# Loading the first activation group in two transfers so the layernorm statistics can start earlier

A Trainium2 kernel in raw Bass, reviewed for correctness before it was run.

## The reference

~~~python
import numpy as np
import jax
import jax.numpy as jnp
def _softmax(x, axis=-1):
    return jax.nn.softmax(x, axis=axis)
def _gelu(x):
    return jax.nn.gelu(x, approximate=True)
def _silu(x):
    return jax.nn.silu(x)
def _sigmoid(x):
    return jax.nn.sigmoid(x)
def _layernorm(x, axis=-1, eps=1e-05):
    m = jnp.mean(x, axis=axis, keepdims=True)
    v = jnp.var(x, axis=axis, keepdims=True)
    return (x - m) / jnp.sqrt(v + eps)
def _scatter_add(tgt, idx, src, axis=0):
    return tgt.at[idx].add(src)
def _segment_sum(src, seg, n):
    return jax.ops.segment_sum(src, seg, n)
kernel_name = 'mk_macaron_d1_jaxref_r8_368061'
def setup_inputs(seed: int=0):
    np.random.seed(seed)
    _w = jnp.asarray
    def _L0_attn_setup():
        import jax, jax.numpy as jnp
        import numpy as np
        B, T, D = (8, 512, 128)
        def log_g(x):
            return jnp.where(x >= 0, jnp.log(jnp.maximum(x, 0) + 0.5), -jax.nn.softplus(-x))
        key = jax.random.key(seed)
        kx, kf, ki, kh = jax.random.split(key, 4)
        s = 1.0 / np.sqrt(D).astype(np.float32)
        return {'x': jax.random.normal(kx, (B, T, D), dtype=jnp.float32), 'Wf': jax.random.normal(kf, (D, D), dtype=jnp.float32) * s, 'Wi': jax.random.normal(ki, (D, D), dtype=jnp.float32) * s, 'Wh': jax.random.normal(kh, (D, D), dtype=jnp.float32) * s}
    _L0_attn_in = _L0_attn_setup()
    def _L0_ffn_setup():
        import jax, jax.numpy as jnp
        import numpy as np
        EPS = 1e-08
        def _ternary_linear(x, w):
            alpha = jnp.mean(jnp.abs(w))
            w_t = jnp.sign(w) * (jnp.abs(w) > 0.5 * alpha).astype(w.dtype)
            w_q = w + jax.lax.stop_gradient(w_t - w)
            d = x.shape[-1]
            rms = jnp.sqrt(jnp.sum(x * x, axis=-1, keepdims=True)) / jnp.sqrt(jnp.asarray(d, x.dtype))
            x_norm = x / (rms + EPS)
            return jnp.einsum('bsd,fd->bsf', x_norm, w_q)
        key = jax.random.key(seed)
        k1, k2, k3 = jax.random.split(key, 3)
        d_model, d_ff = (128, 512)
        B, S = (4, 512)
        x = jax.random.normal(k1, (B, S, d_model), dtype=jnp.float32)
        w_up = jax.random.normal(k2, (d_ff, d_model), dtype=jnp.float32) * 0.02
        w_down = jax.random.normal(k3, (d_model, d_ff), dtype=jnp.float32) * 0.02
        return {'x': x, 'w_up': w_up, 'w_down': w_down}
    _L0_ffn_in = _L0_ffn_setup()
    _d = {'L0_attn_x': _L0_attn_in['x'], 'L0_attn_Wf': _L0_attn_in['Wf'], 'L0_attn_Wi': _L0_attn_in['Wi'], 'L0_attn_Wh': _L0_attn_in['Wh'], 'L0_ffn_w_up': _L0_ffn_in['w_up'], 'L0_ffn_w_down': _L0_ffn_in['w_down']}
    _x0 = _d['L0_attn_x']
    _d['L0_attn_x'] = jax.random.normal(jax.random.fold_in(jax.random.key(seed), 1), (32, 256, 128), dtype=_x0.dtype)
    del _x0
    return _d
def reference(L0_attn_x, L0_attn_Wf, L0_attn_Wi, L0_attn_Wh, L0_ffn_w_up, L0_ffn_w_down):
    def _L0_attn_ref(x, Wf, Wi, Wh):
        import jax, jax.numpy as jnp
        import numpy as np
        B, T, D = (8, 512, 128)
        def log_g(x):
            return jnp.where(x >= 0, jnp.log(jnp.maximum(x, 0) + 0.5), -jax.nn.softplus(-x))
        log_f = jax.nn.log_sigmoid(jnp.einsum('btd,ed->bte', x, Wf))
        log_i = jax.nn.log_sigmoid(jnp.einsum('btd,ed->bte', x, Wi))
        log_tilde_h = log_g(jnp.einsum('btd,ed->bte', x, Wh))
        b, t, d = x.shape
        log_h0 = jnp.full((b, 1, d), jnp.log(jnp.float32(0.5)), dtype=x.dtype)
        log_values = jnp.concatenate([log_h0, log_i + log_tilde_h], axis=1)
        a_star = jnp.concatenate([jnp.zeros((b, 1, d), x.dtype), jnp.cumsum(log_f, axis=1)], axis=1)
        log_h0_plus_b_star = jax.lax.associative_scan(jnp.logaddexp, log_values - a_star, axis=1)
        log_h = a_star + log_h0_plus_b_star
        return jnp.exp(log_h)[:, 1:]
    def _L0_ffn_ref(x, w_up, w_down):
        import jax, jax.numpy as jnp
        import numpy as np
        EPS = 1e-08
        def _ternary_linear(x, w):
            alpha = jnp.mean(jnp.abs(w))
            w_t = jnp.sign(w) * (jnp.abs(w) > 0.5 * alpha).astype(w.dtype)
            w_q = w + jax.lax.stop_gradient(w_t - w)
            d = x.shape[-1]
            rms = jnp.sqrt(jnp.sum(x * x, axis=-1, keepdims=True)) / jnp.sqrt(jnp.asarray(d, x.dtype))
            x_norm = x / (rms + EPS)
            return jnp.einsum('bsd,fd->bsf', x_norm, w_q)
        h = jax.nn.gelu(_ternary_linear(x, w_up), approximate=False)
        return _ternary_linear(h, w_down)
    x = L0_attn_x
    x = x + 0.5 * _L0_ffn_ref(_layernorm(x, axis=-1), L0_ffn_w_up, L0_ffn_w_down)
    x = x + _L0_attn_ref(_layernorm(x, axis=-1), L0_attn_Wf, L0_attn_Wi, L0_attn_Wh)
    x = x + 0.5 * _L0_ffn_ref(_layernorm(x, axis=-1), L0_ffn_w_up, L0_ffn_w_down)
    return x
_drawn_inputs = setup_inputs
def setup_inputs(seed=0):
    import zlib
    import numpy as np
    out = dict(_drawn_inputs(seed))
    spreads = {}
    factors = {}
    for name, (base, spread) in spreads.items():
        noise = np.random.default_rng([zlib.crc32(name.encode()), seed]).standard_normal(out[name].shape)
        drawn = base * np.exp(spread * noise) if base else spread * noise
        out[name] = jnp.asarray(drawn.astype(out[name].dtype))
    for name, factor in factors.items():
        out[name] = (out[name] * factor).astype(out[name].dtype)
    return out
~~~

## The kernel before

This version passed the check below.

Parts that the change does not touch are left out, as marked.

~~~python
from contextlib import ExitStack
import concourse.bass as bass
from concourse import mybir
F32 = mybir.dt.float32
F16 = mybir.dt.float16
BF16 = mybir.dt.bfloat16
ALU = mybir.AluOpType
ACT = mybir.ActivationFunctionType
AXIS = mybir.AxisListType
P = 128
TILES = 4
GT = TILES * P
LN_EPS = 1e-5
RMS_EPS = 1e-8
H_SPLIT = 0.5
XN_SPLIT = 4096.0
POOL_TILES = 2
BY_ACT = 4
HALF = P // 2
OFF_DIAGONAL = -float(2 ** 60)
def build_macaron(nc, x_in, w_f, w_i, w_h, w_up, w_down, x_out):
    batch, seq, d = x_in.shape
# ... lines 23 to 25 left out
    groups = tiles // TILES
    assert d == P and chunks == 4 and GT % seq == 0 and groups % 2 == 0
    x_src = x_in.rearrange("b s d -> (b s) d").rearrange("(n p) d -> p n d", p=P)
    x_dst = x_out.rearrange("b s d -> (b s) d").rearrange("(n p) d -> p n d", p=P)
    with ExitStack() as ctx:
        def sb(name, shape, dt=F32):
            return ctx.enter_context(nc.sbuf_tensor(name, shape, dt))
        def sem(name):
            return ctx.enter_context(nc.semaphore(name))
        X = sb("X", [P, tiles, d])
# ... lines 36 to 55 left out
        shift = [None, sb("shift1", [P, tiles]), sb("shift2", [P, 2 * TILES])]
        rstd1 = sb("rstd1", [P, tiles])
        scale = [sb("scale0", [P, tiles, 2]), None, sb("scale2", [P, tiles, 2])]
        var_eps = sb("var_eps", [P, 2, TILES])
        root = [sb(f"root{l}", [P, 2, TILES, 4]) for l in range(3)]
        den = [sb(f"den{l}", [P, 2, TILES, 2]) for l in range(3)]
        xn = sb("xn", [P, 2, TILES, d])
        xt_hi = sb("xt_hi", [P, 2, GT], F16)
        xt_lo = sb("xt_lo", [P, 2, GT], F16)
        h_hi = sb("h_hi", [P, 2, chunks, GT], F16)
        h_lo = sb("h_lo", [P, 2, chunks, GT], F16)
        square_junk = sb("square_junk", [P, 2, TILES, P], BF16)
        ssq = sb("ssq", [P, 2, TILES])
        rms = sb("rms", [P, 2, TILES])
        rms_den = sb("rms_den", [P, 4, TILES])
        y_scale = sb("y_scale", [P, 4, TILES])
        xt = sb("xt", [P, 2, GT])
        sig_h = sb("sig_h", [P, 2, GT])
        sig_i = sb("sig_i", [P, 2, GT])
        cand = sb("cand", [P, 2, GT])
        inject = sb("inject", [P, 2, GT])
        hidden = sb("hidden", [P, 2, GT])
        T = ctx.enter_context(nc.psum_tensor("T", [P, GT], F32))
        G = ctx.enter_context(nc.psum_tensor("G", [P, TILES, P], F32))
        U01 = ctx.enter_context(nc.psum_tensor("U01", [P, 2, GT], F32))
        U23 = ctx.enter_context(nc.psum_tensor("U23", [P, 2, GT], F32))
        Y = ctx.enter_context(nc.psum_tensor("Y", [P, 2, TILES, d], F32))
        U = [U01, U23]
        Z = [[U01[:, 0, :], U01[:, 1, :], U23[:, 0, :]],
             [U23[:, 1, :], Y[:, 0].rearrange("p t d -> p (t d)"), Y[:, 1].rearrange("p t d -> p (t d)")]]
        O = G
        def z(g):
            if g == 1:
                return [Z[1][0], Z[0][0], Z[0][1]]
            return [Z[0][0], Z[1][1], Z[0][2]] if g == 2 else Z[g % 2]
        LAST = 2 * groups - 1
        scaled = cand[:, 0, :].rearrange("p (t d) -> p t d", d=d)
        def gram_of(F):
            return T[:].rearrange("p (t e) -> p t e", e=P) if F == LAST else G
        def down_tile(F, t):
            return U[t // 2][:, t % 2, 0:d] if F == LAST else Y[:, F % 2, t, :]
        total = [G[:, 0, 0:1], U23[:, 1, 0:1]]
        x_loaded = [sem(f"x_loaded{g}") for g in range(groups)]
        x_stored = sem("x_stored")
        w_up_loaded, w_down_loaded, w_gate_loaded = sem("w_up_loaded"), sem("w_down_loaded"), sem("w_gate_loaded")
        consts_set, ident_zero, floor_set = sem("consts_set"), sem("ident_zero"), sem("floor_set")
        wsum_done, wtotal_done, limit_done = sem("wsum_done"), sem("wtotal_done"), sem("limit_done")
        mask_done = sem("mask_done")
        signs_done, ternary_done = sem("signs_done"), sem("ternary_done")
        w_turned, gate_taken = sem("w_turned"), sem("gate_taken")
        var_first, den_first, xn_first = sem("var_first"), sem("den_first"), sem("xn_first")
        stats_done = [sem(f"stats_done{l}") for l in range(3)]
        mv_done = [sem(f"mv_done{l}") for l in range(3)]
        var_set = [sem(f"var_set{l}") for l in range(3)]
        root_done = [sem(f"root_done{l}") for l in range(3)]
        den_done = [sem(f"den_done{l}") for l in range(3)]
        rstd_done = [sem(f"rstd_done{l}") for l in range(3)]
        shift_done = [None, sem("shift_done1"), sem("shift_done2")]
        xn_act_ready = sem("xn_act_ready")
        xn_ready, xt_ready, xt_taken, hi_ready = sem("xn_ready"), sem("xt_ready"), sem("xt_taken"), sem("hi_ready")
        up_ready, gelu_done = sem("up_ready"), sem("gelu_done")
        h_hi_done, h_lo_done, w_halved = sem("h_hi_done"), sem("h_lo_done"), sem("w_halved")
        gram_done, ssq_done, rms_ready = sem("gram_done"), sem("ssq_done"), sem("rms_ready")
        rms_den_done, y_scale_done = sem("rms_den_done"), sem("y_scale_done")
        down_done, ffn_added, last_added = sem("down_done"), sem("ffn_added"), sem("last_added")
        scaled_done, pool_added, rows_added = sem("scaled_done"), sem("pool_added"), sem("rows_added")
        last_down = sem("last_down")
        gate_ready, sig_done, cand_done = sem("gate_ready"), sem("sig_done"), sem("cand_done")
        inject_done, scan_done = sem("inject_done"), sem("scan_done")
        turned_back, rnn_added = sem("turned_back"), sem("rnn_added")
        block = ctx.enter_context(nc.Block())
        def cols(g, n=TILES):
            return slice(g * TILES, g * TILES + n)
        def rides_with(F):
            l, k = (0, F) if F < groups else (2, F - groups)
            return (l, k + 5) if k + 5 < groups else None
        def rider(l, g):
            return None if g < 5 else g - 5 if l == 0 else g - 5 + groups
        alone = [F for F in range(2 * groups) if not rides_with(F)]
        def rstd(l, c):
            return rstd1[:, c:c + 1] if l == 1 else scale[l][:, c, 0:1]
        def y_factor(F, t):
            if not rides_with(F):
                return y_scale[:, F % 4, t:t + 1]
            l, g = rides_with(F)
            return scale[l][:, g * TILES + t, 1:2]
        def y_ready(engine, F):
            if rides_with(F):
                l, g = rides_with(F)
                engine.wait_ge(rstd_done[l], g + 1)
            else:
                engine.wait_ge(y_scale_done, alone.index(F) + 1)
        def by_both(n):
            return groups + 2 <= n <= 2 * groups
        def of_ffn(F):
            return F % groups
        def diagonal_by_max(F):
            return F >= 2 * groups - 4 or F == groups - 2
        def last_tile_late(F):
            return 1 <= F < groups - 2 or groups < F < 2 * groups - 5
        def up_within_down(F):
            return 2 * groups - 4 <= F < LAST
        @block.sync
        def _(sp):
            for g in range(groups):
                sp.dma_start(X[:, cols(g), :], x_src[:, cols(g), :]).then_inc(x_loaded[g], 16)
                if g == 1:
                    sp.dma_start(up_raw[:], w_up.rearrange("(c p) d -> p c d", p=P)).then_inc(w_up_loaded, 16)
                    sp.dma_start(down_raw[:], w_down).then_inc(w_down_loaded, 16)
                    for n, w in enumerate((w_h, w_i, w_f)):
                        sp.dma_start(gate_raw[:, n, :], w).then_inc(w_gate_loaded, 16)
            for g in range(groups - 2):
                sp.wait_ge(ffn_added, groups + g + 1)
                sp.dma_start(x_dst[:, cols(g), :], X[:, cols(g), :]).then_inc(x_stored, 16)
            sp.wait_ge(last_added, 1)
            sp.dma_start(x_dst[:, tiles - 4:tiles - 2, :], X[:, tiles - 4:tiles - 2, :]).then_inc(x_stored, 16)
            sp.wait_ge(pool_added, 1)
            sp.dma_start(x_dst[:, tiles - 8:tiles - 6, :], X[:, tiles - 8:tiles - 6, :]).then_inc(x_stored, 16)
            sp.wait_ge(rows_added, 1)
            sp.dma_start(x_dst[:, tiles - 6:tiles - 4, :], X[:, tiles - 6:tiles - 4, :]).then_inc(x_stored, 16)
            sp.wait_ge(x_stored, 16 * (groups + 2))
        @block.gpsimd
        def _(pool):
            eng = nc.gpsimd
            eng.memset(ident[:], 0.0).then_inc(ident_zero, 1)
            eng.memset(ones[:], 1.0).then_inc(consts_set, 1)
            eng.memset(half[:], 0.5).then_inc(consts_set, 1)
            eng.memset(minus_half[:], -0.5).then_inc(consts_set, 1)
            pool.wait_ge(ident_zero, 1)
            eng.affine_select(out=ident[:], in_=ident[:], compare_op=ALU.not_equal, fill=1.0, base=0,
                              pattern=[[-1, P]], channel_multiplier=1).then_inc(consts_set, 1)
            def gram_constants():
                eng.memset(ident16[:], 0.0).then_inc(ident_zero, 1)
                eng.memset(off_diag[:], OFF_DIAGONAL).then_inc(ident_zero, 1)
                pool.wait_ge(ident_zero, 3)
                eng.affine_select(out=ident16[:], in_=ident16[:], compare_op=ALU.not_equal, fill=1.0, base=0,
                                  pattern=[[-1, P]], channel_multiplier=1).then_inc(consts_set, 1)
                for n in range(2):
                    eng.affine_select(out=off_diag[:], in_=off_diag[:], compare_op=ALU.not_equal, fill=0.0, base=-n * HALF,
                                      pattern=[[0, TILES], [-1, HALF]], channel_multiplier=1).then_inc(mask_done, 1)
                    pool.wait_ge(mask_done, n + 1)
            def ln_moments(l, g):
                pool.wait_ge(mv_done[l], g + 1)
                eng.tensor_scalar(mv[l][:, cols(g), 2], mv[l][:, cols(g), 1], RMS_EPS ** 2, LN_EPS * RMS_EPS ** 2,
                                  ALU.mult, ALU.add).then_inc(var_set[l], 1)
                eng.tensor_scalar(neg_mean[l][:, cols(g)], mv[l][:, cols(g), 0], -1.0, 1.0,
                                  ALU.mult, ALU.mult).then_inc(var_set[l], 1)
            def ln_roots(l, g):
                F = rider(l, g)
                w = 2 if F is None else 3
                pool.wait_ge(var_set[l], 2 * (g if l == 0 else g + 1))
                if F is not None:
                    pool.wait_ge(ssq_done, F + 1)
                eng.tensor_tensor(root[l][:, g % 2, :, 0:w], mv[l][:, cols(g), 1:1 + w], half[:, :, 0:w],
                                  ALU.pow).then_inc(root_done[l], 1)
                pool.wait_ge(root_done[l], g + 1)
                if F is None:
                    eng.tensor_tensor(den[l][:, g % 2, :, 0], root[l][:, g % 2, :, 0], root[l][:, g % 2, :, 1],
                                      ALU.add).then_inc(den_done[l], 1)
                else:
                    pool.wait_ge(floor_set, 2)
                    eng.tensor_tensor(den[l][:, g % 2], root[l][:, g % 2, :, 0::2], root[l][:, g % 2, :, 1::2],
                                      ALU.add).then_inc(den_done[l], 1)
            def first_roots():
                pool.wait_ge(var_first, 1)
                eng.tensor_tensor(root[0][:, 0, :, 0:2], mv[0][:, cols(0), 1:3], half[:, :, 0:2], ALU.pow).then_inc(root_done[0], 1)
            def rnn_scales(g):
                pool.wait_ge(var_set[1], 2 * (g + 1))
                eng.tensor_tensor(rstd1[:, cols(g)], var_eps[:, g % 2, :], minus_half[:],
                                  ALU.pow).then_inc(rstd_done[1], 1)
                pool.wait_ge(rstd_done[1], g + 1)
                eng.tensor_tensor(shift[1][:, cols(g)], neg_mean[1][:, cols(g)], rstd1[:, cols(g)],
                                  ALU.mult).then_inc(shift_done[1], 1)
            def norm(n):
                l, g = divmod(n, groups)
                pool.wait_ge(rstd_done[l], g + 1)
                if n >= 2:
                    pool.wait_ge(xt_ready, n - 1)
                for t in range(POOL_TILES if by_both(n) else TILES):
                    c = g * TILES + t
                    m = eng.tensor_scalar(xn[:, n % 2, t, :], X[:, c, :], neg_mean[l][:, c:c + 1], rstd(l, c),
                                          ALU.add, ALU.mult)
                m.then_inc(xn_ready, 1)
            def rms_step(F):
                par = F % 2
                pool.wait_ge(ssq_done, F + 1)
                eng.tensor_tensor(rms[:, par, :], ssq[:, par, :], half[:, :, 0], ALU.pow).then_inc(rms_ready, 1)
                pool.wait_ge(rms_ready, alone.index(F) + 1)
                eng.tensor_scalar(rms_den[:, F % 4, :], rms[:, par, :], 2.0 / dff ** 0.5, 2.0 * H_SPLIT * RMS_EPS,
                                  ALU.mult, ALU.add).then_inc(rms_den_done, 1)
            def inject_step(g):
                pool.wait_ge(cand_done, g + 1)
                pool.wait_ge(sig_done, 3 * g + 2)
                if g >= 2:
                    pool.wait_ge(scan_done, g - 1)
                eng.tensor_tensor(inject[:, g % 2, :], sig_i[:, g % 2, :], cand[:, g % 2, :], ALU.mult).then_inc(inject_done, 1)
            gram_constants()
            for l in (0, 2):
                eng.memset(root[l][:, :, :, 3], 2.0 * H_SPLIT * RMS_EPS).then_inc(floor_set, 1)
            first_roots()
            ln_roots(0, 1)
            norm(1)
            ln_roots(0, 2)
            for g in range(2, 4):
                ln_moments(0, g + 1)
                norm(g)
                ln_roots(0, g + 1)
            norm(4)
            ln_moments(0, 5)
            ln_roots(0, 5)
            ln_moments(0, 6)
# ... lines 267 to 313 left out
        def _(act):
# ... lines 315 to 328 left out
            def rnn_moments(g):
                act.wait_ge(mv_done[1], g + 1)
                if g >= 2:
                    act.wait_ge(rstd_done[1], g - 1)
                eng.activation(var_eps[:, g % 2, :], mv[1][:, cols(g), 1], ACT.Copy, bias=LN_EPS).then_inc(var_set[1], 1)
                eng.mul(neg_mean[1][:, cols(g)], mv[1][:, cols(g), 0], -1.0).then_inc(var_set[1], 1)
            def last_moments(g):
                act.wait_ge(mv_done[2], g + 1)
                eng.activation(mv[2][:, cols(g), 2], mv[2][:, cols(g), 1], ACT.Copy, bias=LN_EPS * RMS_EPS ** 2,
                               scale=RMS_EPS ** 2).then_inc(var_set[2], 1)
                eng.mul(neg_mean[2][:, cols(g)], mv[2][:, cols(g), 0], -1.0).then_inc(var_set[2], 1)
            def norm_tile(n, t):
                l, g = divmod(n, groups)
# ... lines 342 to 344 left out
                eng.activation(xn[:, n % 2, t, :], X[:, c, :], ACT.Identity, bias=shift[l][:, c:c + 1],
                               scale=rstd(l, c)).then_inc(xn_act_ready, 1)
            def gelu(F, part):
                act.wait_ge(up_ready, 2 * F + part + 1)
                eng.activation(U[part][:], U[part][:], ACT.Gelu, scale=1.0 / XN_SPLIT).then_inc(gelu_done, 1)
            def h_high(F, part):
                act.wait_ge(gelu_done, 2 * F + part + 1)
                if F >= 2:
                    act.wait_ge(down_done, F - 1)
                eng.mul(h_hi[:, F % 2, 2 * part:2 * part + 2, :], U[part][:], H_SPLIT).then_inc(h_hi_done, 1)
            def scale_rows(F):
                y_ready(act, F)
# ... lines 357 to 372 left out
            def gate(g, n):
                act.wait_ge(gate_ready, 3 * g + n + 1)
                if n == 1 and g >= 2:
                    act.wait_ge(inject_done, g - 1)
                out = (sig_h[:, g % 2, :], sig_i[:, g % 2, :], z(g)[2])[n]
# ... lines 378 to 383 left out
            def sum_squares(F):
                act.wait_ge(gram_done, F + 1)
                if not rides_with(F) and alone.index(F) >= 2:
                    act.wait_ge(rms_ready, alone.index(F) - 1)
                for t in range(TILES):
# ... lines 389 to 396 left out
            def ffn(F, n_next):
# ... lines 398 to 403 left out
                else:
                    for c in range(2):
                        gelu_chunk(c)
                        h_high_chunk(c)
                if F not in (0, groups) and not diagonal_by_max(F - 1):
                    sum_squares(F - 1)
            weight_magnitude(0)
# ... lines 411 to 471 left out
        def _(pe):
# ... lines 473 to 480 left out
            def turn(n):
# ... lines 482 to 487 left out
                m.then_inc(xt_ready, 1)
            def up(F, part):
                n = F if F < groups else F + groups
                if part == 0:
                    pe.wait_ge(xt_taken, n + 1)
                if F == 0:
                    pe.wait_ge(ternary_done, 1)
                elif F == groups:
                    pe.wait_ge(sig_done, 3 * groups - 4 + 2 * part)
                    pe.wait_ge(cand_done, groups - 1 + part)
                    if part == 1:
                        pe.wait_ge(scan_done, groups - 1)
                else:
                    pe.wait_ge(h_lo_done, 2 * F + part - 1)
                for c in range(2):
                    f0 = (2 * part + c) * P
                    pe.matmul(U[part][:, c, :], up_w[:, f0:f0 + P], xt_hi[:, F % 2, :], start=True, stop=False)
                    m = pe.matmul(U[part][:, c, :], up_w[:, f0:f0 + P], xt_lo[:, F % 2, :], start=False, stop=True)
                m.then_inc(up_ready, 1)
            def gram(F):
# ... lines 508 to 517 left out
                for t in range(TILES):
                    for c in range(chunks):
                        m = products(F, t, c, t == TILES - 1 and c == chunks - 1)
                m.then_inc(gram_done, 1)
            def mask(F):
# ... lines 523 to 525 left out
            def products(F, t, c, last):
                for right in (h_hi, h_lo):
                    for n in range(2):
                        e = slice(t * P + n * HALF, t * P + (n + 1) * HALF)
                        m = pe.matmul(gram_of(F)[n * HALF:(n + 1) * HALF, t, 0:HALF], h_hi[:, F % 2, c, e], right[:, F % 2, c, e],
                                      start=False, stop=last and right is h_lo, tile_position=(0, n * HALF))
                return m
            def last_gram(c):
# ... lines 534 to 536 left out
                for t in range(TILES):
                    m = products(LAST, t, c, t == TILES - 1 and c == chunks - 1)
                if c == chunks - 1:
                    m.then_inc(gram_done, 1)
            def down(F, rows=range(TILES)):
                par = F % 2
                if F == 0:
                    pe.wait_ge(w_halved, 1)
                if 2 <= F < LAST and 0 in rows:
                    pe.wait_ge(ffn_added, F - 1)
                for t in rows:
                    for c in range(chunks):
                        for part, w in ((h_hi, down_w), (h_lo, down_w_half)):
                            m = pe.matmul(down_tile(F, t), part[:, par, c, t * P:(t + 1) * P], w[:, c, :],
                                          start=(c == 0 and part is h_hi), stop=(c == chunks - 1 and part is h_lo))
                    if F == LAST:
                        m.then_inc(last_down, 1)
                if TILES - 1 in rows and F < LAST:
                    m.then_inc(down_done, 1)
            def gate(g, n):
# ... lines 557 to 592 left out
                for t in range(TILES):
                    m = pe.transpose(O[:, t, :], hidden[:, g % 2, t * P:(t + 1) * P], ident[:])
                m.then_inc(turned_back, 1)
            def keep_busy(out, n):
                for _ in range(n):
                    pe.matmul(out, ones[:], ones[:], start=True, stop=True)
            pe.wait_ge(consts_set, 4)
            keep_busy(U01[:, 0, 0:P], 13)
            pe.wait_ge(w_up_loaded, 16)
            for c in range(chunks):
                m = pe.transpose(Y[:, 0, c, :], up_raw[:, c, :], ident[:])
            m.then_inc(w_turned, 1)
            keep_busy(U01[:, 0, 0:P], 3)
            weight_total(0)
            turn_first()
            pe.wait_ge(w_down_loaded, 16)
            for c in range(chunks):
                m = pe.transpose(Y[:, 1, c, :], down_raw[:, c * P:(c + 1) * P], ident[:])
            m.then_inc(w_turned, 1)
            pe.wait_ge(w_gate_loaded, 48)
            pe.wait_ge(limit_done, 1)
            for n in range(3):
                m = pe.transpose(G[:, n, :], gate_raw[:, n, :], ident[:])
            m.then_inc(w_turned, 1)
            up(0, 0)
            weight_total(1)
            turn(1)
            pe.wait_ge(limit_done, 2)
            up(0, 1)
            keep_busy(Y[:, 0, 0, :], 7)
            for k in range(1, groups):
                up(k, 0)
                turn(k + 1)
                if last_tile_late(k - 2):
                    down(k - 2, [TILES - 1])
                up(k, 1)
                gram(k - 1)
                down(k - 1, range(TILES - 1) if last_tile_late(k - 1) else range(TILES))
            turn(groups + 1)
            for n in range(3):
                gate(0, n)
            gate(1, 0)
            turn(groups + 2)
            gate(1, 1)
            gate(1, 2)
            gram(groups - 1)
            down(groups - 1)
            turn_back(0)
            for r in range(2, groups - 1):
                turn(groups + r + 1)
                for n in range(3):
                    gate(r, n)
                if r < groups - 2:
                    turn_back(r - 1)
            gate(groups - 1, 0)
            turn(2 * groups)
            gate(groups - 1, 1)
            gate(groups - 1, 2)
            up(groups, 0)
            turn_back(groups - 3)
            up(groups, 1)
            turn_back(groups - 2)
            turn(2 * groups + 1)
            pe.wait_ge(sig_done, 3 * groups - 1)
            keep_busy(Y[:, 0, 0, :], 4)
            up(groups + 1, 0)
            turn_back(groups - 1)
            for k in range(1, groups):
                if k > 1 and not up_within_down(groups + k - 1):
                    up(groups + k, 0)
                if k + 1 < groups:
                    turn(2 * groups + k + 1)
                if last_tile_late(groups + k - 2):
                    down(groups + k - 2, [TILES - 1])
                up(groups + k, 1)
                gram(groups + k - 1)
                if up_within_down(groups + k):
                    down(groups + k - 1, range(0, 2))
                    up(groups + k + 1, 0)
                    down(groups + k - 1, range(2, TILES))
                elif k < groups - 1:
                    down(groups + k - 1, range(TILES - 1) if last_tile_late(groups + k - 1) else range(TILES))
            down(LAST - 1, [0])
            last_gram(0)
            last_gram(1)
            last_gram(2)
            down(LAST - 1, [1])
            last_gram(3)
            down(LAST - 1, [2, 3])
            down(LAST)
        @block.vector
        def _(dve):
            vec = nc.vector
            def weight_limit(n):
                dve.wait_ge(wtotal_done, n + 1)
                vec.tensor_scalar(limit[:, n:n + 1], total[n], 0.5 / (dff * d), None, ALU.mult).then_inc(limit_done, 1)
            def ternary(n):
                dve.wait_ge(signs_done, n + 1)
                dve.wait_ge(limit_done, n + 1)
                out = down_w[:].rearrange("p c d -> p (c d)") if n else up_w[:]
                vec.scalar_tensor_tensor(out=out, in0=magnitude[:, n, :], scalar=limit[:, n:n + 1], in1=signs[:, n, :],
                                         op0=ALU.is_gt, op1=ALU.mult).then_inc(ternary_done, 1)
            def stats(l, g, part=range(TILES)):
                dve.wait_ge(x_loaded[g], 16)
                for t in part:
                    m = vec.bn_stats(st[:, l, g % 2, t, :], X[:, g * TILES + t, :])
                if TILES - 1 in part:
                    m.then_inc(stats_done[l], 1)
            def mean_var(l, g):
                dve.wait_ge(stats_done[l], g + 1)
                for t in range(TILES):
                    m = vec.bn_aggr(mv[l][:, g * TILES + t, 0:2], st[:, l, g % 2, t, :])
                m.then_inc(mv_done[l], 1)
            def scales(l, g):
                dve.wait_ge(den_done[l], g if l == 0 else g + 1)
                if rider(l, g) is None:
                    vec.reciprocal(scale[l][:, cols(g), 0], den[l][:, g % 2, :, 0]).then_inc(rstd_done[l], 1)
                else:
                    vec.reciprocal(scale[l][:, cols(g), :], den[l][:, g % 2]).then_inc(rstd_done[l], 1)
            def shift_last(g):
                dve.wait_ge(rstd_done[2], g + 1)
                vec.tensor_tensor(shift[2][:, cols(g)], neg_mean[2][:, cols(g)], scale[2][:, cols(g), 0],
                                  ALU.mult).then_inc(shift_done[2], 1)
            def first_variances():
                dve.wait_ge(mv_done[0], 1)
                vec.tensor_scalar(mv[0][:, cols(0), 2], mv[0][:, cols(0), 1], RMS_EPS ** 2, LN_EPS * RMS_EPS ** 2,
                                  ALU.mult, ALU.add).then_inc(var_first, 1)
            def early_moments(g):
                dve.wait_ge(mv_done[0], g + 1)
                vec.tensor_scalar(mv[0][:, cols(g), 2], mv[0][:, cols(g), 1], RMS_EPS ** 2, LN_EPS * RMS_EPS ** 2,
                                  ALU.mult, ALU.add).then_inc(var_set[0], 1)
                vec.tensor_scalar(neg_mean[0][:, cols(g)], mv[0][:, cols(g), 0], -1.0, None, ALU.mult).then_inc(var_set[0], 1)
            def first_norm():
                dve.wait_ge(root_done[0], 1)
                vec.tensor_tensor(den[0][:, 0, :, 0], root[0][:, 0, :, 0], root[0][:, 0, :, 1],
                                  ALU.add).then_inc(den_first, 1)
                dve.wait_ge(den_first, 1)
                vec.reciprocal(scale[0][:, cols(0), 0], den[0][:, 0, :, 0]).then_inc(rstd_done[0], 1)
                dve.wait_ge(rstd_done[0], 1)
                for t in range(TILES):
                    vec.tensor_scalar(xn[:, 0, t, :], X[:, t, :], mv[0][:, t, 0:1], rstd(0, t),
                                      ALU.subtract, ALU.mult).then_inc(xn_first, 1)
            def low_part(F):
                dve.wait_ge(hi_ready, F + 1)
                vec.scalar_tensor_tensor(out=xt_lo[:, F % 2, :], in0=T[:], scalar=XN_SPLIT, in1=xt_hi[:, F % 2, :],
                                         op0=ALU.mult, op1=ALU.subtract).then_inc(xt_taken, 1)
            def h_low(F, part):
                dve.wait_ge(h_hi_done, 2 * F + part + 1)
                vec.scalar_tensor_tensor(out=h_lo[:, F % 2, 2 * part:2 * part + 2, :], in0=h_hi[:, F % 2, 2 * part:2 * part + 2, :],
                                         scalar=-1.0 / H_SPLIT, in1=U[part][:], op0=ALU.mult, op1=ALU.add).then_inc(h_lo_done, 1)
            def halve_down():
                dve.wait_ge(ternary_done, 2)
                vec.tensor_scalar(down_w_half[:], down_w[:], H_SPLIT, None, ALU.mult).then_inc(w_halved, 1)
            def h_low_chunk(c):
                dve.wait_ge(h_hi_done, 2 * LAST + 2 + c)
                vec.scalar_tensor_tensor(out=h_lo[:, LAST % 2, 2 + c, :], in0=h_hi[:, LAST % 2, 2 + c, :],
                                         scalar=-1.0 / H_SPLIT, in1=U[1][:, c, :], op0=ALU.mult, op1=ALU.add).then_inc(h_lo_done, 1)
            def sum_squares(F):
                dve.wait_ge(gram_done, F + 1)
                dve.wait_ge(rms_ready, alone.index(F) - 1)
                vec.tensor_reduce(ssq[:, F % 2, :], gram_of(F)[:, :, 0:HALF], AXIS.X, ALU.max).then_inc(ssq_done, 1)
            def scale_y(F):
                dve.wait_ge(rms_den_done, alone.index(F) + 1)
                vec.reciprocal(y_scale[:, F % 4, :], rms_den[:, F % 4, :]).then_inc(y_scale_done, 1)
            def add_ffn(F, rows=range(TILES)):
                y_ready(dve, F)
                if F < LAST:
                    dve.wait_ge(down_done, F + 1)
                for t in rows:
                    if F == LAST:
                        dve.wait_ge(last_down, t + 1)
                    xt_ = X[:, of_ffn(F) * TILES + t, :]
                    m = vec.scalar_tensor_tensor(out=xt_, in0=down_tile(F, t), scalar=y_factor(F, t), in1=xt_,
                                                 op0=ALU.mult, op1=ALU.add)
                    if F == LAST and t % 2 == 1:
                        m.then_inc(last_added, 1)
                if F < LAST and TILES - 1 in rows:
                    m.then_inc(ffn_added, 1)
            def add_scaled_rows():
                dve.wait_ge(scaled_done, 1)
                vec.tensor_tensor(X[:, tiles - 6:tiles - 4, :], scaled[:, 2:4, :], X[:, tiles - 6:tiles - 4, :],
                                  ALU.add).then_inc(rows_added, 1)
            def candidate(g):
                dve.wait_ge(sig_done, 3 * g + 1)
                if g >= 2:
                    dve.wait_ge(inject_done, g - 1)
                vec.scalar_tensor_tensor(out=cand[:, g % 2, :], in0=z(g)[0], scalar=0.5, in1=sig_h[:, g % 2, :],
                                         op0=ALU.add, op1=ALU.max).then_inc(cand_done, 1)
            def scan(g):
                dve.wait_ge(inject_done, g + 1)
                dve.wait_ge(sig_done, 3 * g + 3)
                if g >= 2:
                    dve.wait_ge(turned_back, g - 1)
                for b in range(GT // seq):
                    part = slice(b * seq, (b + 1) * seq)
                    m = vec.tensor_tensor_scan(hidden[:, g % 2, part], z(g)[2][:, part], inject[:, g % 2, part],
                                               0.5, ALU.mult, ALU.add)
                m.then_inc(scan_done, 1)
            def add_rnn(g):
                dve.wait_ge(turned_back, g + 1)
                vec.tensor_tensor(X[:, cols(g), :], O[:], X[:, cols(g), :], ALU.add).then_inc(rnn_added, 1)
            later = [(l, g, t) for l in (1, 2) for g in range(groups) for t in range(TILES)]
            def later_stats(s):
                room = 0 if s < groups - 9 else 1 if s < groups - 5 else 5 if groups - 4 <= s < groups else 4
                later_tiles(room)
            def later_tiles(n):
                for _ in range(min(n, len(later))):
                    l, g, t = later.pop(0)
                    if t == 0:
                        dve.wait_ge(ffn_added if l == 1 else rnn_added, g + 1)
                    m = vec.bn_stats(st[:, l, g % 2, t, :], X[:, g * TILES + t, :])
# ... lines 804 to 806 left out
            def in_halves(E):
                return rides_with(E) and E % groups >= 2
            def finish_ffn(E):
                if in_halves(E):
# ... lines 811 to 951 left out
def kernel(**inputs):
# ... lines 953 to 958 left out
    for name in names:
        a = np.ascontiguousarray(inputs[name])
        arrays[f"in_{name}"] = a
        args.append(nc.dram_tensor(f"in_{name}", a.shape, mybir.dt.from_np(a.dtype), kind="ExternalInput").ap())
    out = nc.dram_tensor("out_x", arrays["in_L0_attn_x"].shape, F32, kind="ExternalOutput").ap()
# ... lines 964 to 966 left out
~~~

## The change

The first thing the vector engine does is take layernorm statistics of group 0, so the start of the kernel waits on the first input load. The change splits the load of group 0 into two transfers of two row tiles each, both counted on `x_loaded[0]`. `stats` begins on tiles 0 and 1 once the count is 16, and waits for 32 before tile 2. The other groups keep one transfer each.

~~~diff
--- before.py
+++ after.py
@@ -157,9 +157,10 @@
             return 2 * groups - 4 <= F < LAST
         @block.sync
         def _(sp):
             for g in range(groups):
-                sp.dma_start(X[:, cols(g), :], x_src[:, cols(g), :]).then_inc(x_loaded[g], 16)
+                for part in (slice(0, 2), slice(2, TILES)) if g == 0 else (cols(g),):
+                    sp.dma_start(X[:, part, :], x_src[:, part, :]).then_inc(x_loaded[g], 16)
                 if g == 1:
                     sp.dma_start(up_raw[:], w_up.rearrange("(c p) d -> p c d", p=P)).then_inc(w_up_loaded, 16)
                     sp.dma_start(down_raw[:], w_down).then_inc(w_down_loaded, 16)
                     for n, w in enumerate((w_h, w_i, w_f)):
@@ -694,8 +695,10 @@
                                          op0=ALU.is_gt, op1=ALU.mult).then_inc(ternary_done, 1)
             def stats(l, g, part=range(TILES)):
                 dve.wait_ge(x_loaded[g], 16)
                 for t in part:
+                    if g == 0 and t == 2:
+                        dve.wait_ge(x_loaded[g], 32)
                     m = vec.bn_stats(st[:, l, g % 2, t, :], X[:, g * TILES + t, :])
                 if TILES - 1 in part:
                     m.then_inc(stats_done[l], 1)
             def mean_var(l, g):
~~~

## The check

The check is the build for the chip, then a run in the instruction-level simulator with its race detector on. The run must end, and the outputs must be finite and agree with the reference within bounds. The ways it can end:

A. it passes
B. a data race: two accesses to the same memory (SBUF, PSUM or DRAM) that nothing orders, a PSUM bank conflict among them
C. a semaphore race: a wait that different increments can meet, or an increment or clear that is not ordered with a wait and can change what the wait sees
D. deadlock or hang: instructions wait on each other for ever, whether the build finds the cycle, the simulator stops, or the run times out
E. NaN or inf turns up in an output or on the way
F. wrong values: finite, but they differ from the reference by more than the check allows
G. a read of memory that was never written or still holds another tile's data, or an access out of bounds
H. the build refuses the kernel: no space, an operand or instruction that the hardware rules do not allow, or a check of the builder such as low-precision accumulation
I. the chip stops the program with an error

## The review, before the run

**Least trusted: the 16 step on `x_loaded[0]`.** The sync engine now issues two loads back to back, `X[:, 0:2, :]` and `X[:, 2:4, :]`. Both end in `.then_inc(x_loaded[g], 16)` with g = 0, and there is no wait between them, so both are in flight on one semaphore.

`stats(0, 0)` then runs `dve.wait_ge(x_loaded[g], 16)` and reads tiles 0 and 1. The value 16 does not name a transfer. Each transfer spans 128 partitions, so by the Trainium skill's page "DMA: Bandwidth & Descriptors" it spreads over 16 DMA engines, and each engine adds one when its share lands.

- Ten increments from the first load and six from the second make 16 while six engines' shares of tiles 0 and 1 are still missing.
- To a checker that takes the increments of the two loads as unordered, the second load's 16 could also meet the wait, which then does not show tiles 0 and 1 landed.

The same page says that completion is not FIFO per issuing engine, and it asks for one semaphore per in-flight transfer. Issuing both loads from `sp` in program order therefore does not close this. A race detector should see a wait at 16 that either of two unordered increments can meet. If it looks only at memory, it would see a `bn_stats` read of X unordered with the load that writes it.

**How the rest of the kernel counts its transfers.**
- The other `x_loaded[g]` receive one transfer and are waited on at 16, the full count.
- `w_up_loaded` and `w_down_loaded` each receive one transfer.
- `w_gate_loaded` receives three, and the visible wait is `wait_ge(w_gate_loaded, 48)`, the total.
- `x_stored` receives groups − 2 + 3 = groups + 1 stores in the visible sync block. The final wait is for `16 * (groups + 2)`, so one more store must sit in the omitted code. The change leaves this alone, and that version passed.
- Nowhere else in the shown code is a partial count of concurrent transfers waited on. The new 16 step is the only one.

**The 32 step.** At t == 2, `dve.wait_ge(x_loaded[g], 32)` needs both full counts. It covers tiles 2 and 3 correctly. A wait at 32 in place of the 16 would have been sound, as would a second semaphore for the second half.

**Downstream readers of group 0.** `mean_var` waits for `stats_done`, which is raised at tile 3 and so after the 32 wait. `first_norm` follows through `mv_done`, `var_first`, `root_done` and `rstd_done`, so its reads of X are ordered after both loads. Omitted code could hold another `x_loaded[0]` wait at 16, which would share the weakness, but none is visible.

**Shapes and indices.** `slice(0, 2)` and `slice(2, TILES)` cover columns 0 to 3 exactly once on both sides of the copy. For g > 0 the tuple `(cols(g),)` gives the old slice. The conditional expression in the `for` header parses as intended. Source and destination are both `[128, 2, 128]` fp32, so nothing is cast and nothing goes out of bounds.

**Deadlock.** The total on `x_loaded[0]` reaches 32, so both waits can be met. No wait was added to `sp`, and no cycle appears.

**PSUM, numerics, space.** No bank, matmul flag, arithmetic or allocation changes. If the loads land in issue order, the values are the same as before. The statistics would be wrong or NaN only if the early read truly overtook the load, and the detector should speak before that.

**What could let it pass.** A simulator that treats transfers of one queue as completing in order would accept 16 as the first load.

Chances: A 17%, B 9%, C 69%, D 1%, E 1%, F 1%, G 1%, H 1%, I 0%.

Forecast: C.

## The result

The version failed with a semaphore race.

~~~text
SemaphoreRace: DVE (I-5843) waits for semaphore $100 x_loaded0 >= 16, which can be met by SP (I-52) (incremented it to 16) and also by SP (I-53) (incremented it to 32): on hardware the wait may pass after either.
~~~

## The repair

A later version passed the same check. Against the failing version:

~~~diff
--- before.py
+++ after.py
@@ -89,18 +89,19 @@
                 return [Z[1][0], Z[0][0], Z[0][1]]
             return [Z[0][0], Z[1][1], Z[0][2]] if g == 2 else Z[g % 2]
         LAST = 2 * groups - 1
         scaled = cand[:, 0, :].rearrange("p (t d) -> p t d", d=d)
         def gram_of(F):
             return T[:].rearrange("p (t e) -> p t e", e=P) if F == LAST else G
         def down_tile(F, t):
             return U[t // 2][:, t % 2, 0:d] if F == LAST else Y[:, F % 2, t, :]
         total = [G[:, 0, 0:1], U23[:, 1, 0:1]]
+        x_first = sem("x_first")
         x_loaded = [sem(f"x_loaded{g}") for g in range(groups)]
         x_stored = sem("x_stored")
         w_up_loaded, w_down_loaded, w_gate_loaded = sem("w_up_loaded"), sem("w_down_loaded"), sem("w_gate_loaded")
         consts_set, ident_zero, floor_set = sem("consts_set"), sem("ident_zero"), sem("floor_set")
         wsum_done, wtotal_done, limit_done = sem("wsum_done"), sem("wtotal_done"), sem("limit_done")
         mask_done = sem("mask_done")
         signs_done, ternary_done = sem("signs_done"), sem("ternary_done")
         w_turned, gate_taken = sem("w_turned"), sem("gate_taken")
         var_first, den_first, xn_first = sem("var_first"), sem("den_first"), sem("xn_first")
@@ -151,21 +152,22 @@
             return F % groups
         def diagonal_by_max(F):
             return F >= 2 * groups - 4 or F == groups - 2
         def last_tile_late(F):
             return 1 <= F < groups - 2 or groups < F < 2 * groups - 5
         def up_within_down(F):
             return 2 * groups - 4 <= F < LAST
         @block.sync
         def _(sp):
-            for g in range(groups):
-                for part in (slice(0, 2), slice(2, TILES)) if g == 0 else (cols(g),):
-                    sp.dma_start(X[:, part, :], x_src[:, part, :]).then_inc(x_loaded[g], 16)
+            sp.dma_start(X[:, 0:2, :], x_src[:, 0:2, :]).then_inc(x_first, 16)
+            sp.dma_start(X[:, 2:TILES, :], x_src[:, 2:TILES, :]).then_inc(x_loaded[0], 16)
+            for g in range(1, groups):
+                sp.dma_start(X[:, cols(g), :], x_src[:, cols(g), :]).then_inc(x_loaded[g], 16)
                 if g == 1:
                     sp.dma_start(up_raw[:], w_up.rearrange("(c p) d -> p c d", p=P)).then_inc(w_up_loaded, 16)
                     sp.dma_start(down_raw[:], w_down).then_inc(w_down_loaded, 16)
                     for n, w in enumerate((w_h, w_i, w_f)):
                         sp.dma_start(gate_raw[:, n, :], w).then_inc(w_gate_loaded, 16)
             for g in range(groups - 2):
                 sp.wait_ge(ffn_added, groups + g + 1)
                 sp.dma_start(x_dst[:, cols(g), :], X[:, cols(g), :]).then_inc(x_stored, 16)
             sp.wait_ge(last_added, 1)
@@ -592,19 +594,19 @@
                 else:
                     pe.wait_ge(rnn_added, g)
                 for t in range(TILES):
                     m = pe.transpose(O[:, t, :], hidden[:, g % 2, t * P:(t + 1) * P], ident[:])
                 m.then_inc(turned_back, 1)
             def keep_busy(out, n):
                 for _ in range(n):
                     pe.matmul(out, ones[:], ones[:], start=True, stop=True)
             pe.wait_ge(consts_set, 4)
-            keep_busy(U01[:, 0, 0:P], 13)
+            keep_busy(U01[:, 0, 0:P], 11)
             pe.wait_ge(w_up_loaded, 16)
             for c in range(chunks):
                 m = pe.transpose(Y[:, 0, c, :], up_raw[:, c, :], ident[:])
             m.then_inc(w_turned, 1)
             keep_busy(U01[:, 0, 0:P], 3)
             weight_total(0)
             turn_first()
             pe.wait_ge(w_down_loaded, 16)
             for c in range(chunks):
@@ -688,22 +690,23 @@
                 dve.wait_ge(wtotal_done, n + 1)
                 vec.tensor_scalar(limit[:, n:n + 1], total[n], 0.5 / (dff * d), None, ALU.mult).then_inc(limit_done, 1)
             def ternary(n):
                 dve.wait_ge(signs_done, n + 1)
                 dve.wait_ge(limit_done, n + 1)
                 out = down_w[:].rearrange("p c d -> p (c d)") if n else up_w[:]
                 vec.scalar_tensor_tensor(out=out, in0=magnitude[:, n, :], scalar=limit[:, n:n + 1], in1=signs[:, n, :],
                                          op0=ALU.is_gt, op1=ALU.mult).then_inc(ternary_done, 1)
             def stats(l, g, part=range(TILES)):
-                dve.wait_ge(x_loaded[g], 16)
                 for t in part:
-                    if g == 0 and t == 2:
-                        dve.wait_ge(x_loaded[g], 32)
+                    if g == 0 and t == 0:
+                        dve.wait_ge(x_first, 16)
+                    elif t == part[0] or g == 0 and t == 2:
+                        dve.wait_ge(x_loaded[g], 16)
                     m = vec.bn_stats(st[:, l, g % 2, t, :], X[:, g * TILES + t, :])
                 if TILES - 1 in part:
                     m.then_inc(stats_done[l], 1)
             def mean_var(l, g):
                 dve.wait_ge(stats_done[l], g + 1)
                 for t in range(TILES):
                     m = vec.bn_aggr(mv[l][:, g * TILES + t, 0:2], st[:, l, g % 2, t, :])
                 m.then_inc(mv_done[l], 1)
             def scales(l, g):
~~~

## Which parts matter

Each of these was run through the same check:

- only the part of the repair at lines 98 to 98 (from `x_loaded = [sem(f"x_loaded{g}") for g in range(groups)]`) of the failing version: failed with a semaphore race, as before
- only the part of the repair at lines 601 to 601 (from `keep_busy(U01[:, 0, 0:P], 13)`) of the failing version: failed with a semaphore race, as before
- the repair without its part at lines 160 to 162 (from `for g in range(groups):`) of the failing version: deadlocked ("DeadlockException: Deadlock detected! / simulate(): machine quiescent with 55 timeline(s) still parked — deadlock: /   core 0 I-132: parked on SemWait { wait: SyncWait { sync_type: semaphore, id: 132, ant_name: Some("var_first"), wait_mode: sem_ge_imm, wait_value: Some(1), wait_reg: None }, receive_overhead_ns: 35 }")
- the repair without its part at lines 601 to 601 (from `keep_busy(U01[:, 0, 0:P], 13)`) of the failing version: passed the check
- the repair without its part at lines 697 to 700 (from `dve.wait_ge(x_loaded[g], 16)`) of the failing version: deadlocked ("DeadlockException: Deadlock detected! / simulate(): machine quiescent with 55 timeline(s) still parked — deadlock: /   core 0 I-132: parked on SemWait { wait: SyncWait { sync_type: semaphore, id: 132, ant_name: Some("var_first"), wait_mode: sem_ge_imm, wait_value: Some(1), wait_reg: None }, receive_overhead_ns: 35 }")

## Why

**The fault.** The change splits the load of group 0 into two transfers and counts both on one semaphore:

- `for part in (slice(0, 2), slice(2, TILES)) if g == 0 else (cols(g),):`
- `sp.dma_start(X[:, part, :], x_src[:, part, :]).then_inc(x_loaded[g], 16)`

For g = 0 the loop body runs twice. `sp` issues both loads with no wait between them, so they are in flight together.

`stats` then treats 16 as "tiles 0 and 1 have landed": `dve.wait_ge(x_loaded[g], 16)` stands before `bn_stats` of tile 0. The semaphore starts at 0 and each load adds 16. If the loads complete one after the other, whichever is first brings it to 16 and the second brings it to 32; on the chip the increments of their DMA engines can also mix, so that 16 is reached with neither load complete. Nothing ties the first 16 to `X[:, 0:2, :]`.

**The message.** It names a DVE wait for `x_loaded0 >= 16` and two SP instructions, I-52 and I-53. The two loads of group 0 are the only increments of that semaphore in the printed code. In the simulated run I-52 took it to 16 and I-53 to 32. The checker objects that either could have met the wait.

Waiting for 32 before tile 2 is sound, because 32 is the total. Only the partial count of 16 is ambiguous.

**What removes it.** Three parts of the repair act together:

- The new `x_first` semaphore.
- The sync block, which puts `X[:, 0:2, :]` on `x_first` and `X[:, 2:TILES, :]` on `x_loaded[0]`, 16 each.
- The waits in `stats`: `x_first` at 16 before tile 0, and `x_loaded[0]` at 16 before tile 2. For other groups the wait stays at 16, before the first tile of the part.

Each of these two semaphores now counts one transfer, and each wait on them asks for the full count. This cures the fault; it does not merely silence the check. The early start on tiles 0 and 1 is kept.

**What the runs of parts show.**

- Declaring `x_first` alone leaves the semaphore race as it was.
- Without the sync-block part, nothing increments `x_first`. DVE stops before tile 0 in `stats(0, 0)`. In DVE's order the increment of `var_first`, in `first_variances`, follows the statistics of group 0 through `mv_done`. The parked instruction waits for `var_first` >= 1, which is the wait in the pool's `first_roots`, so it waits on DVE.
- Without the `stats` part, `x_loaded[0]` receives only 16 while the old code waits for 32 at tile 2. DVE stops there, again before it can raise `var_first`, and the parked wait is the same.
- The change of `keep_busy` from 13 to 11 has nothing to do with the fault. Alone it leaves the race, and the repair passes without it.

**What is not settled.** The failing run does not show whether any value would have been wrong, because the checker stopped at the semaphore. A smaller repair would wait for 32 before tile 0 and drop the 16 step. By the counts it is sound, but it gives up the early start (not run).

## On a chip

The fault can do harm on a chip. The Trainium skill's page "DMA: Bandwidth & Descriptors" says that two in-flight DMAs sharing a semaphore can fill a partial count between them, and reports stale partitions read that way on trn2. Here `bn_stats` could then read tiles 0 and 1 before they land and give wrong layernorm statistics, depending on timing; no chip run of this kernel is shown.

## The review in hindsight

The review named the fault, the lines and the letter. The deciding step was "The value 16 does not name a transfer", backed by counting two increments of 16 in flight against a wait at 16. Its second case, where the second load's 16 meets the wait, is the one closest to the message, which says that the wait may pass after either load.

It also checked the neighbouring semaphores and found each visible wait on a load at its full total, `wait_ge(w_gate_loaded, 48)` among them. That separated the new partial count from sharing a semaphore as such. Its suggestion of a second semaphore for the second half is in substance what the repair does, with the new semaphore on the first half. No real flaw stands out.

## What to carry to other kernels

When one load is split so that a consumer can start early, give each piece its own semaphore, or wait until the shared one holds the total of every transfer that may have been issued on it by then. A partial count on transfers in flight together does not say which transfer has landed, even when one engine issued them in order. After moving an increment to another semaphore, recount every wait on both: the runs without one side of the repair stopped in deadlock.
